# A change to a kernel

A Trainium2 kernel in raw Bass. Each change is traced through the code before it is run; then its result is given, and at the end why.

## The inputs

From the reference program:

~~~python
kernel_name = 'mk_audio_tower_d1_tok_audfeat1024_r4_31e672'
~~~

The reference program's inputs, by name, type and shape:

~~~text
x: float32 [32, 375, 80]
L0_tok_W1: float32 [640, 256]
L0_tok_b1: float32 [256]
L0_tok_W2: float32 [256, 256]
L0_tok_b2: float32 [256]
L0_tok_gamma: float32 [256]
L0_tok_beta: float32 [256]
L0_attn_kernel: float32 [3, 16, 256, 64]
L0_attn_WO: float32 [1, 1024, 256]
L0_ffn_shared_up: float32 [1, 256, 1024]
L0_ffn_shared_down: float32 [1, 1024, 256]
L0_ffn_routed_up: float32 [8, 256, 1024]
L0_ffn_routed_down: float32 [8, 1024, 256]
L0_ffn_router_w: float32 [256, 8]
~~~

## The kernel

This version passes the check below. Parts that the changes do not touch are left out, as marked.

~~~python
from contextlib import ExitStack
import concourse.bass as bass
from concourse import mybir
ALU = mybir.AluOpType
ACT = mybir.ActivationFunctionType
F32 = mybir.dt.float32
F32R = mybir.dt.float32r
I32 = mybir.dt.int32
U32 = mybir.dt.uint32
AX = mybir.AxisListType.X
P = 128
EPS = 1e-5
HI, LO = 0, 1
PASSES = ((HI, HI), (HI, LO), (LO, HI))
class Chain:
    def __init__(self, eng, sem, start=0):
        self.eng, self.sem, self.start, self.n = eng, sem, start, 0
    def then(self, ins):
        self.n += 1
        ins.then_inc(self.sem, 1)
        self.eng.wait_ge(self.sem, self.start + self.n)
def audio_tower_kernel(nc, x, W1, b1, W2, b2, gamma, beta, qkv_w, WO, sh_up, sh_down, rt_up, rt_down, router_w, out):
    B, L, D = x.shape
    STRIDE, FRAMES = 4, 8
    KF = STRIDE * D
    SL = 1 + (L + STRIDE - (L - FRAMES) % STRIDE - FRAMES) // STRIDE
    FG = SL + 1
    TP = 96
    GPITCH = TP + 2
    HD = W2.shape[1]
    MC = HD // P
    GB = 4
    NG = B // GB
    N = GB * TP
    NT = B * TP
    _, H, _, DH = qkv_w.shape
    NJ = H // 2
    SCALE = 1.0 / (DH * DH * H)
    F = sh_up.shape[2]
    FC = F // P
    E = rt_up.shape[0]
    ET = 256
    MAXT = -(-B * SL // ET)
    CAP = MAXT * ET
    KC = (112, 112, 96)
    KO = (0, 112, 224)
    ln_out = nc.dram_tensor("ln_out", (NG, P, 2, MC * N), F32).ap()
    slots = nc.dram_tensor("slots", (E * CAP, HD), F32).ap()
    base = nc.dram_tensor("base", (NG, TP, GB * HD), F32).ap()
    with ExitStack() as ctx:
        def sb(c, name, shape, dt=F32):
            return c.enter_context(nc.sbuf_tensor(name, shape, dt))
        def ps(c, name, shape, dt=F32):
            return c.enter_context(nc.psum_tensor(name, shape, dt))
        def sem(c, name):
            return c.enter_context(nc.semaphore(name))
# ... lines 57 to 66 left out
        top_p = sb(ctx, "top_p", [TP, B, 2])
        slot = sb(ctx, "slot", [TP, 2, B], U32)
# ... lines 69 to 314 left out
        small = [TP, GB, E]
        ex = sb(ctx, "ex", small)
        tops = sb(ctx, "tops", small)
        top_i = sb(ctx, "top_i", small, U32)
        idx = sb(ctx, "idx", [TP, GB, 2])
        mask = sb(ctx, "mask", [TP, 2, GB, E])
        both = sb(ctx, "both", small)
        rank = sb(ctx, "rank", small)
        pick = sb(ctx, "pick", [TP, 2, GB, E])
        slot_f = sb(ctx, "slot_f", [TP, 2, GB])
        slot_now = sb(ctx, "slot_now", [TP, 2, GB], U32)
        row_mx = sb(ctx, "row_mx", [TP, GB])
        row_sum = sb(ctx, "row_sum", [TP, GB])
        next_row = sb(ctx, "next_row", [TP, E])
        numbers = sb(ctx, "numbers", [TP, E])
        before_w = sb(ctx, "before_w", [SL, TP])
        ones_w = sb(ctx, "ones_w", [SL, TP])
        pj_ps = ps(ctx, "pj_ps", [P, 2, 512])
# ... lines 333 to 335 left out
        filled = [sem(ctx, "filled_act"), sem(ctx, "filled_dve")]
        taken = [sem(ctx, "taken_act"), sem(ctx, "taken_dve")]
        h_added = sem(ctx, "h_added")
        affine = sem(ctx, "affine")
        ln = [{k: sem(ctx, "ln%d_%s" % (i + 1, k)) for k in
               ("sq", "log", "root", "square", "scaled", "halved", "rstd", "out", "hi", "lo")} for i in range(2)]
        stored = sem(ctx, "stored")
        kept = sem(ctx, "kept")
        logits_shifted = sem(ctx, "logits_shifted")
        logits_exp = sem(ctx, "logits_exp")
        masks_done = sem(ctx, "masks_done")
        slots_set = sem(ctx, "slots_set")
        scattered = sem(ctx, "scattered")
        cleared = sem(ctx, "cleared")
        probs_there = sem(ctx, "probs_there")
        sending = sem(ctx, "sending")
        r_chain = sem(ctx, "r_chain")
        sh_hi = sem(ctx, "sh_hi")
# ... lines 354 to 356 left out
        with ExitStack() as c:
            NU = 2 * NJ
            VW = 2 * P
# ... lines 360 to 394 left out
            def tiles(kind):
                ahead, behind = kind != "last", kind != "first"
                t = ["q1", "k1", "v00", "v01", "v02", "v03"] + ["mean1"] * ahead + ["q2", "k2", "v10", "v11", "q3", "k3"]
                t += ["var1"] * ahead + ["v12", "v13"] + ["mean2"] * behind + ["q4", "k4"] + ["var2"] * behind
                t += ["v20", "v21", "q5", "k5", "v22", "v23", "q6", "k6"] + ["router", "xt0", "xt1"] * behind
                t += ["q7", "k7", "v30", "v31"] + ["logits"] * behind + ["v32", "v33"]
                t += ["rank"] * behind + ["q0", "k0"] * ahead
                return t
            def bank_of(tile):
                if tile[0] == "v" and tile[1].isdigit():
                    return int(tile[2]) % 2
                return 1 if tile[0] == "k" or tile in ("mean1", "mean2", "router", "logits", "rank") else 0
            SERIES = {"start": ["mean1", "var1", "q0", "k0"], "drain": ["mean2", "var2", "router", "xt0", "xt1", "logits", "rank"]}
            SERIES.update({kind: tiles(kind) for kind in ("first", "middle", "last")})
            def number(g, tile, back=0):
                bank = bank_of(tile)
                series = {kind: [t for t in ts if bank_of(t) == bank] for kind, ts in SERIES.items()}
                size = {kind: len(ts) for kind, ts in series.items()}
                before = size["start"] + size["first"]
                if not isinstance(g, int):
                    return (g - 1) * size["middle"] + (before + series["middle"].index(tile) + 1 - back * size["middle"])
                g -= back
                if g < 0:
                    return series["start"].index(tile) + 1
                if g == 0:
                    return size["start"] + series["first"].index(tile) + 1
                if g < NG - 1:
                    return before + (g - 1) * size["middle"] + series["middle"].index(tile) + 1
                before += (NG - 2) * size["middle"]
                if g == NG - 1:
                    return before + series["last"].index(tile) + 1
                return before + size["last"] + series["drain"].index(tile) + 1
            def ge(eng, s, value):
                if not (isinstance(value, int) and value <= 0):
                    eng.wait_ge(s, value)
            def begin(pe, g, tile):
                ge(pe, taken[bank_of(tile)], number(g, tile) - 1)
            def mean_tile(pe, g, i, n):
                tile = "mean%d" % (i + 1)
                pe.wait_ge(*((affine, n + 1) if i == 0 else (h_added, n + 1)))
                begin(pe, g, tile)
                for m in range(MC):
                    ins = pe.matmul(pj_ps[:, 1, 0:N], mean_w[:, :], hT[:, m, gcols(n)], start=(m == 0), stop=(m == 1))
                ins.then_inc(filled[1], 1)
            def var_tile(pe, g, i, n):
                tile = "var%d" % (i + 1)
                pe.wait_ge(ln[i]["sq"], n + 1)
                begin(pe, g, tile)
                for m in range(MC):
                    ins = pe.matmul(pj_ps[:, 0, 0:N], mean_w[:, :], sq[i][:, m, :], start=(m == 0), stop=(m == 1))
                ins.then_inc(filled[0], 1)
            def router_tile(pe, g, n):
                pe.wait_ge(ln[1]["out"], n + 1)
                begin(pe, g, "router")
                for m in range(MC):
                    ins = pe.matmul(pj_ps[:, 1, 0:N], rw[:, m, :], dev[1][:, m, :], start=(m == 0), stop=(m == 1))
                ins.then_inc(filled[1], 1)
            def rows_tile(pe, g, r, n):
                begin(pe, g, "xt%d" % r)
                for q in range(2):
                    for m in range(MC):
                        b = 2 * r + q
                        ins = pe.transpose(pj_ps[0:TP, 0, q * HD + m * P:q * HD + (m + 1) * P],
                                           dev[1][:, m, b * TP:(b + 1) * TP], ident[:, :])
                ins.then_inc(filled[0], 1)
            def logits_tile(pe, g, n):
                pe.wait_ge(taken[1], number(g, "router"))
                begin(pe, g, "logits")
                for b in range(GB):
                    ins = pe.transpose(pj_ps[0:TP, 1, b * P:(b + 1) * P], lgT[:, b * TP:(b + 1) * TP], ident[:, :])
                ins.then_inc(filled[1], 1)
            def rank_tile(pe, g, n):
                pe.wait_ge(masks_done, n + 1)
                begin(pe, g, "rank")
                pe.matmul(pj_ps[0:TP, 1, 0:GB * E], before_w[:, :], both[0:SL, :, :].rearrange("p b e -> p (b e)"),
                          start=True, stop=False)
                for k in range(1, GB):
                    pe.matmul(pj_ps[0:TP, 1, k * E:GB * E], ones_w[:, :],
                              both[0:SL, 0:GB - k, :].rearrange("p b e -> p (b e)"), start=False, stop=(k == GB - 1))
                for b in range(GB):
                    ins = pe.matmul(pj_ps[0:TP, 1, GB * E:(GB + 1) * E], ones_w[:, :], both[0:SL, b, :],
                                    start=(b == 0), stop=(b == GB - 1))
                ins.then_inc(filled[1], 1)
            def square(act, g, i, n):
                act.wait_ge(taken[1], number(g, "mean%d" % (i + 1)))
                ge(act, ln[i]["rstd"], n)
                act.activation(sq[i][:, :, :], dev[i][:, :, :], ACT.Square).then_inc(ln[i]["sq"], 1)
            def root(act, g, i, n):
                act.wait_ge(filled[0], number(g, "var%d" % (i + 1)))
                ge(act, ln[i]["scaled"], n)
                act.activation(var[i][:, :], pj_ps[:, 0, 0:N], ACT.Identity, bias=eps_c[:, :]).then_inc(taken[0], 1)
                act.wait_ge(taken[0], number(g, "var%d" % (i + 1)))
                ge(act, ln[i]["out"], n)
                act.activation(rstd[i][:, :], var[i][:, :], ACT.Ln).then_inc(ln[i]["log"], 1)
                act.wait_ge(ln[i]["log"], n + 1)
                act.activation(rstd[i][:, :], rstd[i][:, :], ACT.Exp, scale=-0.5).then_inc(ln[i]["root"], 1)
            def halve(act, i, n):
                act.wait_ge(ln[i]["scaled"], n + 1)
                t = sq[i][:, 0, :]
                act.activation(t, t, ACT.Identity, bias=half3_c[:, :], scale=-0.5).then_inc(ln[i]["halved"], 1)
            def hi(act, g, i, n):
                act.wait_ge(ln[i]["out"], n + 1)
                if i == 0:
                    for b in range(2):
                        if not (isinstance(g, int) and g < 0):
                            act.wait_ge(filled[b], number(g, "v3%d" % (2 + b)))
                    act.activation(xg[:, HI, :, :], dev[0][:, :, :], ACT.Copy).then_inc(ln[0]["hi"], 1)
                else:
                    ge(act, stored, n * 16)
                    act.activation(split2[:, HI, :, :], dev[1][:, :, :], ACT.Copy).then_inc(ln[1]["hi"], 1)
            def take_rows(act, g, r, n):
                act.wait_ge(filled[0], number(g, "xt%d" % r))
                if r == 0:
                    ge(act, scattered, n * (2 * GB * 16))
                act.activation(x_rows[:, 2 * r:2 * r + 2, :], pj_ps[0:TP, 0, :].rearrange("p (b n) -> p b n", b=2),
                               ACT.Copy).then_inc(taken[0], 1)
            def exp_logits(act, n):
                act.wait_ge(logits_shifted, n + 1)
                act.activation(ex[:, :, :], ex[:, :, :], ACT.Exp).then_inc(logits_exp, 1)
            def deviation(dve, g, i, n):
                dve.wait_ge(filled[1], number(g, "mean%d" % (i + 1)))
                ge(dve, ln[i]["lo"], n)
                if i == 1:
                    ge(dve, kept, n)
                    if not (isinstance(n, int) and n == 0):
                        dve.wait_ge(filled[0], number(g, "xt1", back=1))
                for m in range(MC):
                    ins = dve.tensor_tensor(dev[i][:, m, :], hT[:, m, gcols(n)], pj_ps[:, 1, 0:N], ALU.subtract)
                ins.then_inc(taken[1], 1)
            def normalise(dve, i, n):
                dve.wait_ge(ln[i]["rstd"], n + 1)
                for m in range(MC):
                    ins = dve.tensor_tensor(dev[i][:, m, :], dev[i][:, m, :], rstd[i][:, :], ALU.mult)
                ins.then_inc(ln[i]["out"], 1)
            def lo(dve, i, n):
                dve.wait_ge(ln[i]["hi"], n + 1)
                to = (xg, split2)[i]
                dve.tensor_tensor(to[:, LO, :, :], dev[i][:, :, :], to[:, HI, :, :], ALU.subtract
                                  ).then_inc(ln[i]["lo"], 1)
            def take_router(dve, g):
                dve.wait_ge(filled[1], number(g, "router"))
                dve.tensor_copy(lgT[:, :], pj_ps[:, 1, 0:N]).then_inc(taken[1], 1)
            R_STEPS = 11
            wide = lambda a: a.unsqueeze(2).broadcast_to(small)
            def route_shift(dve, g, n):
                ch = Chain(dve, r_chain, n * R_STEPS)
                dve.wait_ge(filled[1], number(g, "logits"))
                lg = pj_ps[0:TP, 1, :].rearrange("p (b e) -> p b e", b=GB)[:, :, 0:E]
                dve.tensor_copy(ex[:, :, :], lg).then_inc(taken[1], 1)
                dve.wait_ge(taken[1], number(g, "logits"))
                ch.then(dve.tensor_reduce(row_mx[:, :], ex[:, :, :], AX, ALU.max))
                dve.tensor_tensor(ex[:, :, :], ex[:, :, :], wide(row_mx[:, :]), ALU.subtract).then_inc(logits_shifted, 1)
            def route_top(dve, n):
                ch = Chain(dve, r_chain, n * R_STEPS + 1)
                dve.wait_ge(logits_exp, n + 1)
                ch.then(dve.tensor_reduce(row_sum[:, :], ex[:, :, :], AX, ALU.add))
                ch.then(dve.reciprocal(row_sum[:, :], row_sum[:, :]))
                ch.then(dve.tensor_tensor(ex[:, :, :], ex[:, :, :], wide(row_sum[:, :]), ALU.mult))
                dve.sem_inc(probs_there, 1)
                for b in range(GB):
                    ins = dve.max(out=tops[:, b, :], in_=ex[:, b, :])
                ch.then(ins)
            def route_masks(dve, n):
                ch = Chain(dve, r_chain, n * R_STEPS + 5)
                dve.tensor_copy(top_p[:, bass.ds(n * GB, GB), :], tops[:, :, 0:2])
                for b in range(GB):
                    ins = dve.max_index(out=top_i[:, b, :], in_max=tops[:, b, :], in_values=ex[:, b, :])
                ch.then(ins)
                ch.then(dve.tensor_copy(idx[:, :, :], top_i[:, :, 0:2]))
                every = numbers[:, :].unsqueeze(1).broadcast_to(small)
                for k in range(2):
                    ins = dve.tensor_tensor(mask[:, k, :, :], idx[:, :, k:k + 1].broadcast_to(small), every, ALU.is_equal)
                ch.then(ins)
                dve.tensor_tensor(both[:, :, :], mask[:, 0, :, :], mask[:, 1, :, :], ALU.add).then_inc(masks_done, 1)
            def route_slots(dve, g, n):
                ch = Chain(dve, r_chain, n * R_STEPS + 8)
                dve.wait_ge(filled[1], number(g, "rank"))
                at = pj_ps[0:TP, 1, 0:GB * E].rearrange("p (b e) -> p b e", e=E)
                ch.then(dve.tensor_tensor(rank[:, :, :], at, next_row[:, :].unsqueeze(1).broadcast_to(small), ALU.add))
                dve.tensor_tensor(next_row[:, :], next_row[:, :], pj_ps[0:TP, 1, GB * E:(GB + 1) * E], ALU.add
                                  ).then_inc(taken[1], 1)
                for k in range(2):
                    ins = dve.tensor_tensor(pick[:, k, :, :], mask[:, k, :, :], rank[:, :, :], ALU.mult)
                ch.then(ins)
                ch.then(dve.tensor_reduce(slot_f[:, :, :], pick[:, :, :, :], AX, ALU.add))
                ge(dve, scattered, n * (2 * GB * 16))
                dve.tensor_copy(slot[:, :, bass.ds(n * GB, GB)], slot_f[:, :, :])
                dve.tensor_copy(slot_now[:, :, :], slot_f[:, :, :]).then_inc(slots_set, 1)
            def newton(pool, i, n, step):
                t = sq[i][:, 0, :]
                if step == 0:
                    pool.wait_ge(ln[i]["root"], n + 1)
                    pool.tensor_tensor(t, rstd[i][:, :], rstd[i][:, :], ALU.mult).then_inc(ln[i]["square"], 1)
                    pool.wait_ge(ln[i]["square"], n + 1)
                    pool.tensor_tensor(t, t, var[i][:, :], ALU.mult).then_inc(ln[i]["scaled"], 1)
                else:
                    pool.wait_ge(ln[i]["halved"], n + 1)
                    pool.tensor_tensor(rstd[i][:, :], rstd[i][:, :], t, ALU.mult).then_inc(ln[i]["rstd"], 1)
            def keep(pool, n):
                pool.wait_ge(ln[1]["out"], n + 1)
                pool.tensor_tensor(hT[:, :, gcols(n)], hT[:, :, gcols(n)], dev[1][:, :, :], ALU.add).then_inc(kept, 1)
            def scatter(pool, n, i, rows_at):
                if i == 0:
                    pool.wait_ge(slots_set, n + 1)
                    pool.wait_ge(taken[0], rows_at)
                    pool.wait_ge(cleared, E * 16)
                    pool.sem_inc(sending, 1)
                b, k = divmod(i, 2)
                pool.indirect_dma_start(
                    out=slots, out_offset=bass.IndirectOffsetOnAxis(ap=slot_now[0:SL, k, b:b + 1], axis=0),
                    in_=x_rows[0:SL, b, :], in_offset=None).then_inc(scattered, 16)
# ... lines 606 to 631 left out
            def _(pe):
                def v_tile(g, tile):
                    jj, b = int(tile[1]), int(tile[2])
                    begin(pe, g, tile)
                    k = 0
                    for m in range(MC):
                        for dp, wp in PASSES:
                            at = m * 1024 + jj * VW
                            ins = pe.matmul(pj_ps[0:TP, b % 2, 0:VW], xg[:, dp, m, b * TP:(b + 1) * TP],
                                            wB[:, wp, at:at + VW], start=(k == 0), stop=(k == 5))
                            k += 1
                    ins.then_inc(filled[b % 2], 1)
                def qk_tile(g, tile):
                    t, j = (0, 1)[tile[0] == "k"], int(tile[1])
                    begin(pe, g, tile)
                    k = 0
                    for m in range(MC):
                        for wp, dp in PASSES:
                            at = m * 2048 + t * 1024 + j * P
                            ins = pe.matmul(pj_ps[:, t, 0:N], wA[:, wp, at:at + P], xg[:, dp, m, :],
                                            start=(k == 0), stop=(k == 5))
                            k += 1
                    ins.then_inc(filled[t], 1)
# ... lines 655 to 693 left out
                                            start=(j == 0 and k == 0), stop=(j == NJ - 1 and k == 2))
                    ins.then_inc(wo_done, 1)
                def group(g, behind, ahead):
                    V = {0: "00 01", 1: "02 03", 3: "10 11", 5: "12 13", 7: "20 21", 9: "22 23", 12: "30 31", 13: "32 33"}
                    for s in range(NU):
                        scores(g, s)
                        if s % 2 == 0 and s // 2 + 1 < NJ:
                            qk_tile(g, "q%d" % (s // 2 + 1))
                            qk_tile(g, "k%d" % (s // 2 + 1))
                        if s == NU - 1 and behind:
                            rank_tile(pe, g, g - 1)
                        if s == NU - 1 and ahead:
                            pe.wait_ge(ln[0]["lo"], g + 2)
                            qk_tile(g, "q0")
                            qk_tile(g, "k0")
                        for v in V.get(s, "").split():
                            v_tile(g, "v" + v)
                        for lag, what in ((2, turn), (3, values)):
                            if s >= lag:
                                what(g, s - lag)
                            elif behind:
                                what(g - 1, NU + s - lag)
                        if s % 2 and s >= 5:
                            output(g, (s - 5) // 2)
                        elif s in (1, 3) and behind:
                            output(g - 1, NJ - 2 + s // 2)
                        if s == 1 and ahead:
                            mean_tile(pe, g, 0, g + 1)
                        if s == 4 and ahead:
                            var_tile(pe, g, 0, g + 1)
                        if behind:
                            if s == 5:
                                mean_tile(pe, g, 1, g - 1)
                            if s == 6:
                                var_tile(pe, g, 1, g - 1)
                            if s == 11:
                                router_tile(pe, g, g - 1)
                                rows_tile(pe, g, 0, g - 1)
                                rows_tile(pe, g, 1, g - 1)
                            if s == 12:
                                logits_tile(pe, g, g - 1)
                def start():
                    pe.wait_ge(rw_in, 16)
                    pe.wait_ge(tri_set, 2)
                    mean_tile(pe, -1, 0, 0)
                    var_tile(pe, -1, 0, 0)
                    pe.wait_ge(ln[0]["lo"], 1)
                    qk_tile(-1, "q0")
                    qk_tile(-1, "k0")
# ... lines 743 to 753 left out
            def _(act):
                def take(g, tile):
                    act.wait_ge(filled[0], number(g, tile))
# ... lines 757 to 786 left out
                        ins = act.activation(oT[rows, j % 2, HI, 2 * half:2 * half + 2, :], o4[rows, :, h, :], ACT.Copy)
                    ins.then_inc(o_hi, 1)
                def group(g, behind, ahead):
                    V = {0: "00", 1: "02", 3: "10", 5: "12", 7: "20", 9: "22", 12: "30", 13: "32"}
                    for s in range(NU):
                        if s == 6 and behind:
                            square(act, g, 1, g - 1)
                        if s == 7 and behind:
                            root(act, g, 1, g - 1)
                        if s % 2 == 0 and s // 2 + 1 < NJ:
                            take_q(g, s // 2 + 1, g)
                        if s == NU - 1 and ahead:
                            take_q(g, 0, g + 1)
                        if s in V:
                            take_v(g, "v" + V[s])
                        if s >= 2:
                            take_turned(g, s - 2)
                        elif behind:
                            take_turned(g - 1, NU + s - 2)
                        exps(g, s)
                        if s >= 3:
                            take_o(g, s - 3)
                        elif behind:
                            take_o(g - 1, NU + s - 3)
                        if ahead:
                            if s == 0:
                                normalise_batch(g + 1)
                            if s == 2:
                                square(act, g, 0, g + 1)
                            if s == 4:
                                root(act, g, 0, g + 1)
                            if s == 6:
                                halve(act, 0, g + 1)
                            if s == 14:
                                hi(act, g, 0, g + 1)
                        if behind:
                            if s == 8:
                                halve(act, 1, g - 1)
                            if s == 11:
                                hi(act, g, 1, g - 1)
                                take_rows(act, g, 0, g - 1)
                                take_rows(act, g, 1, g - 1)
                            if s == 13:
                                exp_logits(act, g - 1)
                        if not ahead and s >= 13:
                            shared_hi(s - 13)
                def shared_hi(q):
                    act.wait_ge(filled[1], number(NG - 1, "k7"))
                    act.wait_ge(raw2_in, 32)
                    cols = slice(q * 1024, (q + 1) * 1024)
                    act.activation(wA[:, HI, cols], raw2[:, cols], ACT.Copy).then_inc(sh_hi, 1)
                def start():
                    normalise_batch(0)
                    square(act, -1, 0, 0)
                    root(act, -1, 0, 0)
                    halve(act, 0, 0)
                    hi(act, -1, 0, 0)
                    act.wait_ge(ring_zero, 4)
                    take_q(-1, 0, 0)
# ... lines 846 to 855 left out
            def _(dve):
                def take(g, tile):
                    dve.wait_ge(filled[1], number(g, tile))
                def take_k(g, j, n):
                    take(g, "k%d" % j)
                    ge(dve, scores_done, n * NU + 2 * (j - 1))
                    for h in range(2):
                        rows = slice(h * DH, (h + 1) * DH)
                        ins = dve.tensor_copy(kB[rows, j % 2, :, h, :],
                                              pj_ps[rows, 1, 0:N].rearrange("p (b t) -> p b t", b=GB))
                    ins.then_inc(taken[1], 1)
# ... lines 867 to 871 left out
                def add(n):
                    dve.wait_ge(wo_done, n * NJ + NJ)
                    for m in range(MC):
                        ins = dve.tensor_tensor(hT[:, m, gcols(n)], hT[:, m, gcols(n)], y_ps[:, m, 0:N], ALU.add)
                    ins.then_inc(h_added, 1)
                def shift(g, u):
                    dve.wait_ge(scores_done, g * NU + (u + 1))
                    s4 = s_ps[:, u % 2, 0:4 * TP].rearrange("p (i t) -> p i t", i=4)[:, :, 0:SL]
                    dve.tensor_reduce(mx[:, u % 2, :], s4, AX, ALU.max).then_inc(max_done, 1)
                    ge(dve, turned, g * NU + (u - 3))
                    dve.wait_ge(max_done, g * NU + (u + 1))
                    dve.tensor_tensor(prob[:, u % 4, :, 0:SL], s4, mx[:, u % 2, :].unsqueeze(2).broadcast_to([TP, 4, SL]),
                                      ALU.subtract).then_inc(shifted, 1)
                def total(g, u):
                    dve.wait_ge(exp_done, g * NU + (u + 1))
                    ge(dve, scaled, g * NU + (u - 1))
                    dve.tensor_reduce(sm[:, u % 2, :], prob[:, u % 4, :, 0:SL], AX, ALU.add).then_inc(sum_done, 1)
                    dve.wait_ge(sum_done, g * NU + (u + 1))
                    dve.reciprocal(rc[:, u % 2, :], sm[:, u % 2, :]).then_inc(recip_done, 1)
                def take_o(g, u):
                    j, half = divmod(u, 2)
# ... lines 893 to 897 left out
                        ins = dve.tensor_tensor(oT[rows, j % 2, LO, clips, :], o4[rows, :, h, :],
                                                oT[rows, j % 2, HI, clips, :], ALU.subtract)
                    ins.then_inc(o_lo, 1)
                def group(g, behind, ahead):
                    V = {0: "01", 1: "03", 3: "11", 5: "13", 7: "21", 9: "23", 12: "31", 13: "33"}
                    for s in range(NU):
                        shift(g, s)
                        if s % 2 == 0 and s // 2 + 1 < NJ:
                            take_k(g, s // 2 + 1, g)
                        if s >= 1:
                            total(g, s - 1)
                        elif behind:
                            total(g - 1, NU - 1)
                        if s == NU - 1 and behind:
                            route_slots(dve, g, g - 1)
                        if s == NU - 1 and ahead:
                            take_k(g, 0, g + 1)
                        if s in V:
                            take_v(g, "v" + V[s])
                        if s >= 3:
                            take_o(g, s - 3)
                        elif behind:
                            take_o(g - 1, NU + s - 3)
                        if s == 3 and behind:
                            add(g - 1)
                        if ahead:
                            if s == 1:
                                deviation(dve, g, 0, g + 1)
                            if s == 9:
                                normalise(dve, 0, g + 1)
                            if s == 14:
                                lo(dve, 0, g + 1)
                        if behind:
                            if s == 5:
                                deviation(dve, g, 1, g - 1)
                            if s == 10:
                                normalise(dve, 1, g - 1)
                            if s == 11:
                                lo(dve, 1, g - 1)
                                take_router(dve, g)
                            if s == 12:
                                route_shift(dve, g, g - 1)
                            if s == 13:
                                route_top(dve, g - 1)
                            if s == 14:
                                route_masks(dve, g - 1)
                        if not ahead and s >= 14:
                            shared_lo(s - 14)
                def shared_lo(q):
                    dve.wait_ge(sh_hi, q + 1)
                    cols = slice(q * 1024, (q + 1) * 1024)
                    dve.tensor_tensor(wA[:, LO, cols], raw2[:, cols], wA[:, HI, cols], ALU.subtract)
# ... lines 950 to 971 left out
            def _(pool):
                def group(g, behind, ahead, scattering=True):
                    for u in range(NU):
                        pool.wait_ge(recip_done, g * NU + (u + 1))
                        p = prob[:, u % 4, :, 0:SL]
                        pool.tensor_tensor(p, p, rc[:, u % 2, :].unsqueeze(2).broadcast_to([TP, 4, SL]), ALU.mult
                                           ).then_inc(scaled, 1)
                        if ahead:
                            if u == 4:
                                newton(pool, 0, g + 1, 0)
                            if u == 7:
                                newton(pool, 0, g + 1, 1)
                        if behind:
                            if u == 6:
                                newton(pool, 1, g - 1, 0)
                            if u == 8:
                                newton(pool, 1, g - 1, 1)
                            if u == 11:
                                keep(pool, g - 1)
                        if scattering and u < 2 * GB:
                            scatter(pool, g - 2, u, number(g, "xt1", back=1))
                def start():
# ... lines 994 to 996 left out
                    pool.memset(zeros[:, :], 0.0).then_inc(ring_zero, 1)
                    pool.memset(before_w[:, :], 1.0).then_inc(ones_set, 1)
                    pool.memset(ones_w[:, :], 1.0).then_inc(tri_set, 1)
                    pool.wait_ge(ones_set, 1)
                    pool.affine_select(out=before_w[:, :], in_=before_w[:, :], compare_op=ALU.is_gt, fill=0.0, base=0,
# ... lines 1002 to 1013 left out
        with ExitStack() as c:
            G1 = 3
            YR = 8
# ... lines 1017 to 1070 left out
            LN, LG = NG - 1, NG
# ... lines 1072 to 1349 left out
                def w0_part(q):
                    cols = slice(q * 1024, (q + 1) * 1024)
                    act.activation(wB[:, HI, cols], raw[:, cols], ACT.Copy).then_inc(w0_hi, 1)
# ... lines 1353 to 1398 left out
            def _(dve):
                def split(g, f):
                    dve.wait_ge(gelu_done, g * FC + (f + 1))
                    dve.tensor_copy(act_s[:, HI, f, :], act_f[:, f % 2, :]).then_inc(act_hi, 1)
                    dve.wait_ge(act_hi, g * FC + (f + 1))
                    dve.tensor_tensor(act_s[:, LO, f, :], act_f[:, f % 2, :], act_s[:, HI, f, :], ALU.subtract
                                      ).then_inc(act_lo, 1)
                def add(g):
                    dve.wait_ge(dn_done, g + 1)
                    dve.wait_ge(bt_done, g * 2)
                    for m in range(MC):
                        ins = dve.tensor_tensor(bg[:, m, :], hT[:, m, gcols(g)], dn_ps[:, m, 0:N], ALU.add)
                    ins.then_inc(summed, 1)
# ... lines 1412 to 1427 left out
                def w0_part(q):
                    cols = slice(q * 1024, (q + 1) * 1024)
                    dve.wait_ge(w0_hi, q + 1)
                    dve.tensor_tensor(wB[:, LO, cols], raw[:, cols], wB[:, HI, cols], ALU.subtract).then_inc(w0_lo, 1)
                def splits(g, fs=range(FC)):
                    for f in fs:
                        split(g, f)
# ... lines 1435 to 1456 left out
                splits(0, range(6, FC))
                take_router(dve, LG)
                add(0)
                route_shift(dve, LG, LN)
                route_top(dve, LN)
                splits(1, range(0, 2))
                route_masks(dve, LN)
                splits(1, range(2, 4))
                route_slots(dve, LG, LN)
                splits(1, range(4, FC))
                add(1)
                w0_part(0)
# ... lines 1469 to 1508 left out
_INS = ["x", "L0_tok_W1", "L0_tok_b1", "L0_tok_W2", "L0_tok_b2", "L0_tok_gamma", "L0_tok_beta", "L0_attn_kernel",
        "L0_attn_WO", "L0_ffn_shared_up", "L0_ffn_shared_down", "L0_ffn_routed_up", "L0_ffn_routed_down",
        "L0_ffn_router_w"]
def kernel(**inputs):
# ... lines 1513 to 1517 left out
    for name in _INS:
        a = np.ascontiguousarray(inputs[name])
        arrays[f"in_{name}"] = a
        args.append(nc.dram_tensor(f"in_{name}", a.shape, mybir.dt.from_np(a.dtype), kind="ExternalInput").ap())
    shape = (inputs["x"].shape[0], 93, inputs["L0_tok_W2"].shape[1])
    args.append(nc.dram_tensor("out_0", shape, F32, kind="ExternalOutput").ap())
# ... lines 1524 to 1527 left out
~~~

## The check

Each version is built for the chip and then run in the instruction-level simulator with its race detector on. The run must end, and the outputs must be finite and agree with the reference within bounds. A version can fail by a data race, a semaphore race, a deadlock, NaN or inf, wrong values, a read of memory that it has not written, or a refusal by the build. The simulator fills memory that was never written with NaN and refuses most reads of bytes that still belong to an earlier tile. The race detector takes semaphore waits and drains, with what follows from them, as order. Queue order serves between TensorE's matmuls and transposes, except in the row-tile case below; on another engine it does not order a compute instruction's write after an earlier compute instruction's read, whatever the distance. It also counts as data races, when nothing orders them, two engines on one PSUM bank and 32-partition quadrant, reads included; two matmuls from different row tiles of one tiling mode into one bank and quadrant; and two Pool instructions in which different Q7 cores both read or both write the same 16 partitions, the cores being counted from each operand's start partition. A wait on an engine's compute instruction covers its earlier compute instructions. Most reads of SBUF or PSUM bytes last written under another tensor's name are refused, padding included.

## Change 1, to the kernel above

~~~diff
--- before.py
+++ after.py
@@ -347,6 +347,7 @@
         slots_set = sem(ctx, "slots_set")
         scattered = sem(ctx, "scattered")
         cleared = sem(ctx, "cleared")
+        slots_known = sem(ctx, "slots_known")
         probs_there = sem(ctx, "probs_there")
         sending = sem(ctx, "sending")
         r_chain = sem(ctx, "r_chain")
@@ -397,7 +398,7 @@
                 t = ["q1", "k1", "v00", "v01", "v02", "v03"] + ["mean1"] * ahead + ["q2", "k2", "v10", "v11", "q3", "k3"]
                 t += ["var1"] * ahead + ["v12", "v13"] + ["mean2"] * behind + ["q4", "k4"] + ["var2"] * behind
                 t += ["v20", "v21", "q5", "k5", "v22", "v23", "q6", "k6"] + ["router", "xt0", "xt1"] * behind
-                t += ["q7", "k7", "v30", "v31"] + ["logits"] * behind + ["v32", "v33"]
+                t += ["v30", "v31"] + ["logits"] * behind + ["q7", "k7", "v32", "v33"]
                 t += ["rank"] * behind + ["q0", "k0"] * ahead
                 return t
             def bank_of(tile):
@@ -466,13 +467,14 @@
             def rank_tile(pe, g, n):
                 pe.wait_ge(masks_done, n + 1)
                 begin(pe, g, "rank")
-                pe.matmul(pj_ps[0:TP, 1, 0:GB * E], before_w[:, :], both[0:SL, :, :].rearrange("p b e -> p (b e)"),
+                to = pj_ps[0:TP, 1, 0:(GB + 1) * E]
+                pe.matmul(to[:, 0:GB * E], before_w[:, :], both[0:SL, :, :].rearrange("p b e -> p (b e)"),
                           start=True, stop=False)
                 for k in range(1, GB):
-                    pe.matmul(pj_ps[0:TP, 1, k * E:GB * E], ones_w[:, :],
+                    pe.matmul(to[:, k * E:GB * E], ones_w[:, :],
                               both[0:SL, 0:GB - k, :].rearrange("p b e -> p (b e)"), start=False, stop=(k == GB - 1))
                 for b in range(GB):
-                    ins = pe.matmul(pj_ps[0:TP, 1, GB * E:(GB + 1) * E], ones_w[:, :], both[0:SL, b, :],
+                    ins = pe.matmul(to[:, GB * E:(GB + 1) * E], ones_w[:, :], both[0:SL, b, :],
                                     start=(b == 0), stop=(b == GB - 1))
                 ins.then_inc(filled[1], 1)
             def square(act, g, i, n):
@@ -535,51 +537,70 @@
                 dve.wait_ge(filled[1], number(g, "router"))
                 dve.tensor_copy(lgT[:, :], pj_ps[:, 1, 0:N]).then_inc(taken[1], 1)
             R_STEPS = 11
+            R_AFTER = {"max": 1, "shift": 2, "recip": 3, "scale": 4, "top": 5, "index": 6, "expert": 7, "masks": 8,
+                       "both": 9, "pick": 10, "slots": 11}
             wide = lambda a: a.unsqueeze(2).broadcast_to(small)
-            def route_shift(dve, g, n):
-                ch = Chain(dve, r_chain, n * R_STEPS)
-                dve.wait_ge(filled[1], number(g, "logits"))
-                lg = pj_ps[0:TP, 1, :].rearrange("p (b e) -> p b e", b=GB)[:, :, 0:E]
-                dve.tensor_copy(ex[:, :, :], lg).then_inc(taken[1], 1)
-                dve.wait_ge(taken[1], number(g, "logits"))
-                ch.then(dve.tensor_reduce(row_mx[:, :], ex[:, :, :], AX, ALU.max))
-                dve.tensor_tensor(ex[:, :, :], ex[:, :, :], wide(row_mx[:, :]), ALU.subtract).then_inc(logits_shifted, 1)
-            def route_top(dve, n):
-                ch = Chain(dve, r_chain, n * R_STEPS + 1)
-                dve.wait_ge(logits_exp, n + 1)
-                ch.then(dve.tensor_reduce(row_sum[:, :], ex[:, :, :], AX, ALU.add))
-                ch.then(dve.reciprocal(row_sum[:, :], row_sum[:, :]))
-                ch.then(dve.tensor_tensor(ex[:, :, :], ex[:, :, :], wide(row_sum[:, :]), ALU.mult))
-                dve.sem_inc(probs_there, 1)
-                for b in range(GB):
-                    ins = dve.max(out=tops[:, b, :], in_=ex[:, b, :])
-                ch.then(ins)
-            def route_masks(dve, n):
-                ch = Chain(dve, r_chain, n * R_STEPS + 5)
-                dve.tensor_copy(top_p[:, bass.ds(n * GB, GB), :], tops[:, :, 0:2])
-                for b in range(GB):
-                    ins = dve.max_index(out=top_i[:, b, :], in_max=tops[:, b, :], in_values=ex[:, b, :])
-                ch.then(ins)
-                ch.then(dve.tensor_copy(idx[:, :, :], top_i[:, :, 0:2]))
-                every = numbers[:, :].unsqueeze(1).broadcast_to(small)
-                for k in range(2):
-                    ins = dve.tensor_tensor(mask[:, k, :, :], idx[:, :, k:k + 1].broadcast_to(small), every, ALU.is_equal)
-                ch.then(ins)
-                dve.tensor_tensor(both[:, :, :], mask[:, 0, :, :], mask[:, 1, :, :], ALU.add).then_inc(masks_done, 1)
-            def route_slots(dve, g, n):
-                ch = Chain(dve, r_chain, n * R_STEPS + 8)
+            def route(dve, n, step, at=None):
+                done = lambda ins: ins.then_inc(r_chain, 1)
+                if step in R_AFTER:
+                    dve.wait_ge(r_chain, n * R_STEPS + R_AFTER[step])
+                if step == "copy":
+                    done(dve.tensor_copy(ex[:, :, :], at))
+                elif step == "max":
+                    done(dve.tensor_reduce(row_mx[:, :], ex[:, :, :], AX, ALU.max))
+                elif step == "shift":
+                    dve.tensor_tensor(ex[:, :, :], ex[:, :, :], wide(row_mx[:, :]), ALU.subtract
+                                      ).then_inc(logits_shifted, 1)
+                elif step == "sum":
+                    dve.wait_ge(logits_exp, n + 1)
+                    done(dve.tensor_reduce(row_sum[:, :], ex[:, :, :], AX, ALU.add))
+                elif step == "recip":
+                    done(dve.reciprocal(row_sum[:, :], row_sum[:, :]))
+                elif step == "scale":
+                    done(dve.tensor_tensor(ex[:, :, :], ex[:, :, :], wide(row_sum[:, :]), ALU.mult))
+                elif step == "top":
+                    dve.sem_inc(probs_there, 1)
+                    for b in range(GB):
+                        ins = dve.max(out=tops[:, b, :], in_=ex[:, b, :])
+                    done(ins)
+                elif step == "index":
+                    dve.tensor_copy(top_p[:, bass.ds(n * GB, GB), :], tops[:, :, 0:2])
+                    for b in range(GB):
+                        ins = dve.max_index(out=top_i[:, b, :], in_max=tops[:, b, :], in_values=ex[:, b, :])
+                    done(ins)
+                elif step == "expert":
+                    done(dve.tensor_copy(idx[:, :, :], top_i[:, :, 0:2]))
+                elif step == "masks":
+                    every = numbers[:, :].unsqueeze(1).broadcast_to(small)
+                    for k in range(2):
+                        ins = dve.tensor_tensor(mask[:, k, :, :], idx[:, :, k:k + 1].broadcast_to(small), every, ALU.is_equal)
+                    done(ins)
+                elif step == "both":
+                    dve.tensor_tensor(both[:, :, :], mask[:, 0, :, :], mask[:, 1, :, :], ALU.add).then_inc(masks_done, 1)
+                elif step == "rank":
+                    ranks = at[:, 0:GB * E].rearrange("p (b e) -> p b e", e=E)
+                    done(dve.tensor_tensor(rank[:, :, :], ranks, next_row[:, :].unsqueeze(1).broadcast_to(small), ALU.add))
+                elif step == "pick":
+                    for k in range(2):
+                        ins = dve.tensor_tensor(pick[:, k, :, :], mask[:, k, :, :], rank[:, :, :], ALU.mult)
+                    done(ins)
+                elif step == "slots":
+                    dve.tensor_reduce(slot_f[:, :, :], pick[:, :, :, :], AX, ALU.add).then_inc(slots_known, 1)
+                    ge(dve, scattered, n * (2 * GB * 16))
+                    dve.wait_ge(slots_known, n + 1)
+                    dve.tensor_copy(slot[:, :, bass.ds(n * GB, GB)], slot_f[:, :, :])
+                    dve.tensor_copy(slot_now[:, :, :], slot_f[:, :, :]).then_inc(slots_set, 1)
+            def take_ranks(dve, g, n):
                 dve.wait_ge(filled[1], number(g, "rank"))
-                at = pj_ps[0:TP, 1, 0:GB * E].rearrange("p (b e) -> p b e", e=E)
-                ch.then(dve.tensor_tensor(rank[:, :, :], at, next_row[:, :].unsqueeze(1).broadcast_to(small), ALU.add))
+                route(dve, n, "rank", pj_ps[0:TP, 1, 0:(GB + 1) * E])
+                dve.wait_ge(r_chain, n * R_STEPS + 10)
                 dve.tensor_tensor(next_row[:, :], next_row[:, :], pj_ps[0:TP, 1, GB * E:(GB + 1) * E], ALU.add
                                   ).then_inc(taken[1], 1)
-                for k in range(2):
-                    ins = dve.tensor_tensor(pick[:, k, :, :], mask[:, k, :, :], rank[:, :, :], ALU.mult)
-                ch.then(ins)
-                ch.then(dve.tensor_reduce(slot_f[:, :, :], pick[:, :, :, :], AX, ALU.add))
-                ge(dve, scattered, n * (2 * GB * 16))
-                dve.tensor_copy(slot[:, :, bass.ds(n * GB, GB)], slot_f[:, :, :])
-                dve.tensor_copy(slot_now[:, :, :], slot_f[:, :, :]).then_inc(slots_set, 1)
+            def take_logits(dve, g, n):
+                dve.wait_ge(filled[1], number(g, "logits"))
+                route(dve, n, "copy", pj_ps[0:TP, 1, :].rearrange("p (b e) -> p b e", b=GB)[:, :, 0:E])
+                dve.wait_ge(r_chain, n * R_STEPS + 1)
+                dve.sem_inc(taken[1], 1)
             def newton(pool, i, n, step):
                 t = sq[i][:, 0, :]
                 if step == 0:
@@ -694,18 +715,12 @@
                                             start=(j == 0 and k == 0), stop=(j == NJ - 1 and k == 2))
                     ins.then_inc(wo_done, 1)
                 def group(g, behind, ahead):
-                    V = {0: "00 01", 1: "02 03", 3: "10 11", 5: "12 13", 7: "20 21", 9: "22 23", 12: "30 31", 13: "32 33"}
+                    V = {0: "00 01", 1: "02 03", 3: "10 11", 5: "12 13", 7: "20 21", 9: "22 23", 11: "30 31", 12: "32 33"}
                     for s in range(NU):
                         scores(g, s)
                         if s % 2 == 0 and s // 2 + 1 < NJ:
                             qk_tile(g, "q%d" % (s // 2 + 1))
                             qk_tile(g, "k%d" % (s // 2 + 1))
-                        if s == NU - 1 and behind:
-                            rank_tile(pe, g, g - 1)
-                        if s == NU - 1 and ahead:
-                            pe.wait_ge(ln[0]["lo"], g + 2)
-                            qk_tile(g, "q0")
-                            qk_tile(g, "k0")
                         for v in V.get(s, "").split():
                             v_tile(g, "v" + v)
                         for lag, what in ((2, turn), (3, values)):
@@ -713,6 +728,12 @@
                                 what(g, s - lag)
                             elif behind:
                                 what(g - 1, NU + s - lag)
+                            if s == NU - 1 and lag == 2 and behind:
+                                rank_tile(pe, g, g - 1)
+                            if s == NU - 1 and lag == 2 and ahead:
+                                pe.wait_ge(ln[0]["lo"], g + 2)
+                                qk_tile(g, "q0")
+                                qk_tile(g, "k0")
                         if s % 2 and s >= 5:
                             output(g, (s - 5) // 2)
                         elif s in (1, 3) and behind:
@@ -726,11 +747,11 @@
                                 mean_tile(pe, g, 1, g - 1)
                             if s == 6:
                                 var_tile(pe, g, 1, g - 1)
-                            if s == 11:
+                            if s == 10:
                                 router_tile(pe, g, g - 1)
                                 rows_tile(pe, g, 0, g - 1)
                                 rows_tile(pe, g, 1, g - 1)
-                            if s == 12:
+                            if s == 11:
                                 logits_tile(pe, g, g - 1)
                 def start():
                     pe.wait_ge(rw_in, 16)
@@ -787,7 +808,7 @@
                         ins = act.activation(oT[rows, j % 2, HI, 2 * half:2 * half + 2, :], o4[rows, :, h, :], ACT.Copy)
                     ins.then_inc(o_hi, 1)
                 def group(g, behind, ahead):
-                    V = {0: "00", 1: "02", 3: "10", 5: "12", 7: "20", 9: "22", 12: "30", 13: "32"}
+                    V = {0: "00", 1: "02", 3: "10", 5: "12", 7: "20", 9: "22", 11: "30", 12: "32"}
                     for s in range(NU):
                         if s == 6 and behind:
                             square(act, g, 1, g - 1)
@@ -817,16 +838,16 @@
                                 root(act, g, 0, g + 1)
                             if s == 6:
                                 halve(act, 0, g + 1)
-                            if s == 14:
+                            if s == 12:
                                 hi(act, g, 0, g + 1)
                         if behind:
-                            if s == 8:
+                            if s == 7:
                                 halve(act, 1, g - 1)
-                            if s == 11:
+                            if s == 10:
                                 hi(act, g, 1, g - 1)
                                 take_rows(act, g, 0, g - 1)
                                 take_rows(act, g, 1, g - 1)
-                            if s == 13:
+                            if s == 12:
                                 exp_logits(act, g - 1)
                         if not ahead and s >= 13:
                             shared_hi(s - 13)
@@ -898,18 +919,27 @@
                         ins = dve.tensor_tensor(oT[rows, j % 2, LO, clips, :], o4[rows, :, h, :],
                                                 oT[rows, j % 2, HI, clips, :], ALU.subtract)
                     ins.then_inc(o_lo, 1)
+                def routing(s, place, n):
+                    plan = {12: ("max", "shift", ""), 13: ("sum", "recip", "scale top"), 14: ("index", "expert", "masks both"),
+                            15: ("", "", "pick slots")}
+                    for step in plan.get(s, ("", "", ""))[place].split():
+                        route(dve, n, step)
                 def group(g, behind, ahead):
-                    V = {0: "01", 1: "03", 3: "11", 5: "13", 7: "21", 9: "23", 12: "31", 13: "33"}
+                    V = {0: "01", 1: "03", 3: "11", 5: "13", 7: "21", 9: "23", 11: "31", 12: "33"}
                     for s in range(NU):
                         shift(g, s)
+                        if behind:
+                            routing(s, 0, g - 1)
                         if s % 2 == 0 and s // 2 + 1 < NJ:
                             take_k(g, s // 2 + 1, g)
                         if s >= 1:
                             total(g, s - 1)
                         elif behind:
                             total(g - 1, NU - 1)
+                        if behind:
+                            routing(s, 1, g - 1)
                         if s == NU - 1 and behind:
-                            route_slots(dve, g, g - 1)
+                            take_ranks(dve, g, g - 1)
                         if s == NU - 1 and ahead:
                             take_k(g, 0, g + 1)
                         if s in V:
@@ -923,24 +953,21 @@
                         if ahead:
                             if s == 1:
                                 deviation(dve, g, 0, g + 1)
-                            if s == 9:
+                            if s == 10:
                                 normalise(dve, 0, g + 1)
-                            if s == 14:
+                            if s == 12:
                                 lo(dve, 0, g + 1)
                         if behind:
                             if s == 5:
                                 deviation(dve, g, 1, g - 1)
+                            if s == 9:
+                                normalise(dve, 1, g - 1)
                             if s == 10:
-                                normalise(dve, 1, g - 1)
-                            if s == 11:
                                 lo(dve, 1, g - 1)
                                 take_router(dve, g)
-                            if s == 12:
-                                route_shift(dve, g, g - 1)
-                            if s == 13:
-                                route_top(dve, g - 1)
-                            if s == 14:
-                                route_masks(dve, g - 1)
+                            if s == 11:
+                                take_logits(dve, g, g - 1)
+                            routing(s, 2, g - 1)
                         if not ahead and s >= 14:
                             shared_lo(s - 14)
                 def shared_lo(q):
@@ -979,14 +1006,14 @@
                         if ahead:
                             if u == 4:
                                 newton(pool, 0, g + 1, 0)
-                            if u == 7:
+                            if u == 8:
                                 newton(pool, 0, g + 1, 1)
                         if behind:
                             if u == 6:
                                 newton(pool, 1, g - 1, 0)
-                            if u == 8:
+                            if u == 7:
                                 newton(pool, 1, g - 1, 1)
-                            if u == 11:
+                            if u == 10:
                                 keep(pool, g - 1)
                         if scattering and u < 2 * GB:
                             scatter(pool, g - 2, u, number(g, "xt1", back=1))
@@ -1457,12 +1484,19 @@
                 splits(0, range(6, FC))
                 take_router(dve, LG)
                 add(0)
-                route_shift(dve, LG, LN)
-                route_top(dve, LN)
-                splits(1, range(0, 2))
-                route_masks(dve, LN)
+                take_logits(dve, LG, LN)
+                for step in ("max", "shift", "sum", "recip", "scale", "top"):
+                    route(dve, LN, step)
+                splits(1, range(0, 1))
+                route(dve, LN, "index")
+                route(dve, LN, "expert")
+                splits(1, range(1, 2))
+                route(dve, LN, "masks")
+                route(dve, LN, "both")
                 splits(1, range(2, 4))
-                route_slots(dve, LG, LN)
+                take_ranks(dve, LG, LN)
+                route(dve, LN, "pick")
+                route(dve, LN, "slots")
                 splits(1, range(4, FC))
                 add(1)
                 w0_part(0)
~~~

### Trace

1. The diff in order.
- New semaphore `slots_known`.
- `tiles`: "q7","k7" move behind "v30","v31","logits"; this alters `number` for banks 0 and 1 of `pj_ps`.
- `rank_tile`: the same columns, reached through `to`.
- `route_shift/top/masks/slots` become `route(step)`, `take_ranks` and `take_logits`; they touch `r_chain`, `taken[1]`, `slots_known`, `ex`, `tops`, `mask`, `rank`, `slot_f`, `next_row`.
- PE group: v3 tiles at s=11/12, rank/q0/k0 after `turn`, router and rows at s=10, logits at s=11.
- ACT group: v30/v32 at 11/12, `hi` 0 at 12, `halve` 1 at 7, `hi` 1 and rows at 10, `exp_logits` at 12.
- DVE group: `routing`, `normalise` 0 at 10 and 1 at 9, `lo` 0 at 12 and 1 at 10, router at 10, logits at 11.
- Pool: newton(0,1) at u=8, newton(1,1) at u=7, `keep` at 10.
- Drain: the steps are spread among `splits`.

2. Does `r_chain` still count 11 per group? `done` is called by copy 1, max 2, sum 3, recip 4, scale 5, top 6, index 7, expert 8, masks 9, rank 10, pick 11. `R_AFTER` has max 1, shift 2, recip 3, scale 4, top 5, index 6, expert 7, masks 8, both 9, pick 10, slots 11. Each names its predecessor, and group n+1 starts at n*11+11. The sum has no entry but waits `logits_exp`, which follows `logits_shifted`. Only DVE increments the semaphore, each time after waiting for the previous count or for something that follows it. Copy of group n+1 comes after the "slots" wait for 11. No wait can be met by another increment.

3. Buffer hazards on DVE.
- `ex`: shift waits max; scale waits recip, so sum is covered; the next copy follows the wait on index (expert waits 7).
- `tops`: the copy to `top_p` precedes max_index on DVE, and the wait for 7 covers it before the next `max`.
- `mask`: "slots" waits 11, so pick has read it.
- `both`: read by PE, and `take_ranks` waits `filled[1]` for rank before any later write.
- `next_row`: rank reads it, and the wait `n * R_STEPS + 10` precedes the update. The update precedes pick, and "slots" waiting for 11 covers it for the next group's read.
- `slot_f`: reduce gives `slots_known`, waited at n+1 before both copies. The next reduce is behind many waits on later DVE instructions, which cover the copies.
- `slot_now`: guarded by `scattered` at n*128, as before.

4. Can `dve.sem_inc(taken[1], 1)` release bank 1 too soon? The Trainium skill's PSUM page warns that an increment on a trailing nop is not a completion signal. Here it stands after `dve.wait_ge(r_chain, n * R_STEPS + 1)`, and that count comes from the copy itself. The PSUM read is finished, and so is the earlier v31 copy that also increments `taken[1]`. PE then writes k7 under `begin`. The next `taken[1]` increment, k7's copy, needs `filled[1]`, hence that sem_inc. Order is complete.

5. Tile order against bank order, middle group. PE: s=10 q6 k6 router xt0 xt1; s=11 v30 v31 logits; s=12 q7 k7 v32 v33; s=15 rank q0 k0. The list reads exactly that way.
- Bank 0 on ACT: q6, then xt0 xt1 at s=10, v30 at 11, q7 and v32 at 12, q0 at 15. This is the series order.
- Bank 1 on DVE: k6, router at 10; v31, logits at 11; k7, v33 at 12; rank, k0 at 15. Same.
- Of these tiles, "first" drops router, rows, logits and rank; "last" drops q0 and k0. The calls are conditioned identically, and `start` and `drain` series are unchanged.

6. Could `hi` 0 at s=12 overwrite `xg` while PE reads? It waits `filled[0]` at v32 and `filled[1]` at v33. q7 and k7 now stand directly before these on PE, so every reader of `xg` is behind the two waits. `lo` waits on `hi`. The readers q0 and k0 wait `ln[0]["lo"]` at g+2.

7. Deadlock, layer norm 1 moved earlier. ACT s=7: `root`, later `halve`, which waits `scaled`. Pool u=6 gives that after recip 7, from DVE total(6) at s=7, which needs exps(6) of ACT s=6. Pool u=7 needs total(7) at DVE s=8 and the halve of ACT s=7. DVE s=9 normalise waits on Pool u=7. PE router at s=10, ACT `hi` at s=10 and Pool `keep` at u=10 all come after. No back edge.
For norm 0: halve at ACT s=6, Pool u=8 after total(8) at DVE s=9, normalise at DVE s=10. Closed.

8. s=10 and s=11. PE xt1 waits for xt0 taken by ACT after `hi` 1. ACT before that wants exps(10), turned(8) and o(7), and PE issues turn(8) and values(7) before the rows. `take_rows` waits `scattered` (g-1)*128; Pool issues those scatters at u=0..7. At s=11 PE logits wait v31 taken, which is in DVE s=11 before `take_logits`.

9. s=12. ACT `hi` needs v33, which needs k7 taken by DVE early in s=12, before DVE's `lo` waits on `hi`. `exp_logits` needs `logits_shifted`, from place 1 of DVE s=12. DVE s=13 "sum" then waits on ACT's last act of s=12, which wants nothing from DVE s=13. `take_turned(10)` needs Pool u=10, which waits total(10) at DVE s=11 and normalise at s=9.

10. s=15. PE turn(13) needs Pool u=13, hence total(13) at DVE s=14. rank needs `masks_done`, from DVE s=14. k0 needs rank taken, and DVE does that before its take_o(12), which wants values(12) after k0. ACT waits q0 before turned(13), and PE puts turn(13) before q0; turn can only depend on earlier ACT takes at s=14 or before. No cycle shows.

11. V one step early: `take_v` is left out. If the V store had two slots, v3 at s=11 would follow values(7) at PE s=10, the same one-step margin as v2 at s=7 over values(3) at s=6. Nothing printed contradicts it, and the text is not guessed at.

12. Last group and drain. `shared_hi` waits k7; the last `wA` reader is still k7, and q7 precedes it. In the drain, `masks_done` still comes after splits(1, 0..1) and `take_ranks` after splits(1, 2..3), as before, so PE's rank cannot meet a new cycle there. `add(0)` keeps its place.

13. Legality. `to[:, ...]` and `at[:, 0:GB*E].rearrange` slice an access pattern, as `[:, :, 0:E]` already did. One more semaphore is small growth; no SBUF is added. Pool instructions keep start partition 0.

14. Nothing found fails. The riskiest new access is PE's k7 write to bank 1 after logits, released by a bare sem_inc; `dve.wait_ge(r_chain, n * R_STEPS + 1)` closes it. The forecast is a pass; the remaining doubt lies in left-out waits such as `take_v` and `turn`.

Verdict before the run: it passes the check (chance of passing: 87 in 100).

### Result

The version passed the check.

## Why change 1 passed

A near version failed with a data race:

~~~text
RaceCondition: Single-core race (core 0)
WRITE(next_row) without proper synchronization with prior op READ(next_row) which is DVE instruction #421, but this WRITE is only synchronized with DVE instructions through #419.
Prior Instruction I-4292 : DVE TensorTensor wait:S[filled_dve]>=R[DVE_tmp_4289] out=[dt.float32@rank_set:[[32, 96], [1, 32]]] in=[dt.float32@pj_ps_set+512:[[1024, 96], [1, 32]], dt.float32@next_row_set:[[8, 96], [0, 4], [1, 8]]] op=AluOpType.add 
Current Instruction I-4293 : DVE TensorTensor out=[dt.float32@next_row_set:[[8, 96], [1, 8]]] in=[dt.float32@next_row_set:[[8, 96], [1, 8]], dt.float32@pj_ps_set+544:[[1024, 96], [1, 8]]] op=AluOpType.add  update:S[r_chain]++1
~~~

From that version to this one:

~~~diff
--- before.py
+++ after.py
@@ -537,12 +537,12 @@
                 dve.wait_ge(filled[1], number(g, "router"))
                 dve.tensor_copy(lgT[:, :], pj_ps[:, 1, 0:N]).then_inc(taken[1], 1)
-            R_STEPS = 10
+            R_STEPS = 11
+            R_AFTER = {"max": 1, "shift": 2, "recip": 3, "scale": 4, "top": 5, "index": 6, "expert": 7, "masks": 8,
+                       "both": 9, "pick": 10, "slots": 11}
             wide = lambda a: a.unsqueeze(2).broadcast_to(small)
             def route(dve, n, step, at=None):
                 done = lambda ins: ins.then_inc(r_chain, 1)
-                before = ("copy", "max", "shift", "sum", "recip", "scale", "top", "index", "expert", "masks", "both",
-                          "rank", "pick", "slots").index(step)
-                if step in ("max", "shift", "recip", "scale", "top", "index", "expert", "masks", "both", "pick", "slots"):
-                    dve.wait_ge(r_chain, n * R_STEPS + (before if before < 3 else before - 1 if before < 11 else before - 3))
+                if step in R_AFTER:
+                    dve.wait_ge(r_chain, n * R_STEPS + R_AFTER[step])
                 if step == "copy":
                     done(dve.tensor_copy(ex[:, :, :], at))
@@ -580,6 +580,5 @@
                 elif step == "rank":
                     ranks = at[:, 0:GB * E].rearrange("p (b e) -> p b e", e=E)
-                    dve.tensor_tensor(rank[:, :, :], ranks, next_row[:, :].unsqueeze(1).broadcast_to(small), ALU.add)
-                    done(dve.tensor_tensor(next_row[:, :], next_row[:, :], at[:, GB * E:(GB + 1) * E], ALU.add))
+                    done(dve.tensor_tensor(rank[:, :, :], ranks, next_row[:, :].unsqueeze(1).broadcast_to(small), ALU.add))
                 elif step == "pick":
                     for k in range(2):
@@ -595,6 +594,7 @@
                 dve.wait_ge(filled[1], number(g, "rank"))
                 route(dve, n, "rank", pj_ps[0:TP, 1, 0:(GB + 1) * E])
-                dve.wait_ge(r_chain, n * R_STEPS + 9)
-                dve.sem_inc(taken[1], 1)
+                dve.wait_ge(r_chain, n * R_STEPS + 10)
+                dve.tensor_tensor(next_row[:, :], next_row[:, :], pj_ps[0:TP, 1, GB * E:(GB + 1) * E], ALU.add
+                                  ).then_inc(taken[1], 1)
             def take_logits(dve, g, n):
                 dve.wait_ge(filled[1], number(g, "logits"))
~~~

The change splits the router's DVE work into steps spread over the loop, so each step must wait for the DVE step whose bytes it reads or overwrites. The place where this most easily breaks is `next_row`: the "rank" step reads it, and `take_ranks` then rewrites it. In the passing version `done` sits on the `rank` add, and `dve.wait_ge(r_chain, n * R_STEPS + 10)` stands before the `next_row` add. Copy through rank make ten increments, so 10 means that the read has finished. The update then increments `taken[1]` itself, so PE's bank is released after both PSUM reads.

The near version issued the two adds back to back. The message names the pair: I-4292 reads `next_row_set`, carries no update and is DVE instruction #421; I-4293 writes `next_row_set`, while DVE is synchronized only through #419. The wait on 9 came after both. The deciding rule is the check's: on DVE, queue order does not order a write after an earlier read. The kernel before the change had the wait too, from `ch.then(...)` around the rank add.

On a chip. No chip run of this version is shown, and a pass in the simulator leaves that open.

The trace in hindsight. The forecast was right. Step 3 decided it: "rank reads it, and the wait `n * R_STEPS + 10` precedes the update". Step 2's recount holds: eleven increments per group, with rank the tenth. Step 11 rested on the left-out `take_v`, and steps 8 to 10 partly on left-out `turn`, `values`, `exps` and `take_turned`; the pass settles those doubts for the simulator. Step 14 named the `k7` write behind a bare `sem_inc` as the riskiest access; it is closed by the line quoted there, but the near version shows `next_row` to be the place that broke.

To carry over. When a chained sequence of DVE instructions is regrouped into steps, check for each in-place update that a semaphore wait that covers the earlier reader, or an explicit drain, stands before the write, and where it is a wait, recount the chain so that the waited value includes that reader.
